# A change to a kernel

A Trainium2 kernel in raw Bass. Each change is traced through the code before it is run; then its result is given, and at the end why.

## The inputs

From the reference program:

~~~python
kernel_name = 'mk_early_fusion_d1_tok_img1024_r4_79979d'
~~~

The reference program's inputs, by name, type and shape:

~~~text
x: float32 [16, 3, 96, 96]
txt: float32 [16, 77, 256]
L0_tok_W: float32 [768, 256]
L0_tok_b: float32 [256]
L0_tok_cls_token: float32 [1, 1, 256]
L0_tok_pos_embedding: float32 [1, 37, 256]
L0_tok_gamma: float32 [256]
L0_tok_beta: float32 [256]
L0_attn_W_dq: float32 [128, 256]
L0_attn_W_uq: float32 [256, 128]
L0_attn_W_dkv: float32 [128, 256]
L0_attn_W_uk: float32 [256, 128]
L0_attn_W_uv: float32 [256, 128]
L0_attn_W_o: float32 [256, 256]
L0_ffn_w_gate: float32 [1024, 256]
L0_ffn_w_up: float32 [1024, 256]
L0_ffn_w_down: float32 [256, 1024]
~~~

## The kernel

This version passes the check below. Parts that the changes do not touch are left out, as marked.

~~~python
from contextlib import ExitStack
import concourse.bass as bass
from concourse import mybir
F32 = mybir.dt.float32
BF16 = mybir.dt.bfloat16
ALU = mybir.AluOpType
ACT = mybir.ActivationFunctionType
AX_X = mybir.AxisListType.X
P = 128
BATCH = 16
PAIRS = BATCH // 2
PATCH = 16
SIDE = 6
NPATCH = SIDE * SIDE
IMG = NPATCH + 1
TXT = 77
T = IMG + TXT
E = 256
EK = E // P
PK = 3 * PATCH * PATCH // P
B_AT = 64
ROWS = B_AT + IMG
HEADS = 16
HS = E // HEADS
LAT = 128
BANKS = 4
HPB = HEADS // BANKS
PARTS = 3
COPIES = 8
SHIFT = P - T
INNER = 1024
IK = INNER // P
HALF = INNER // 2
EPS = 1e-5
TINY = 1e-5
QMAX = 127.0
MAGIC = 1.5 * 2.0 ** 23
NEG = -1e30
def fusion_kernel(nc, patches, txt, tok_w, tok_b, cls, pos, gamma, beta, w_dq, w_uqT, w_dkv, w_uk,
                  w_uv, w_oT, w_gateT, w_upT, w_downT, identity, masks, out):
    with ExitStack() as ctx:
        def sb(name, shape, dt=F32):
            return ctx.enter_context(nc.sbuf_tensor(name, shape, dt))
        def psum(name, shape):
            return ctx.enter_context(nc.psum_tensor(name, shape, F32))
        def sem(name):
            return ctx.enter_context(nc.semaphore(name))
        ident = sb("ident", [P, P])
        ident_h = sb("ident_h", [P, P], BF16)
        picks = sb("picks", [P, BANKS + 1, P], BF16)
        mask_sb = sb("mask_sb", [P, 2, T], BF16)
        maxmask = sb("maxmask", [P, 2, HPB, T], BF16)
        w_emb = sb("w_emb", [P, PK, E])
        tokbias = sb("tokbias", [P, E])
        posrow = sb("posrow", [P, E])
# ... lines 56 to 58 left out
        uqT_sb = sb("uqT_sb", [P, E])
        dkv_sb = sb("dkv_sb", [P, E])
        uk_sb = sb("uk_sb", [P, EK, LAT])
        uv_sb = sb("uv_sb", [P, EK, LAT])
# ... lines 63 to 65 left out
        w_qkv = sb("w_qkv", [P, EK, 3 * E])
        wg_f = sb("wg_f", [P, EK * INNER])
        wu_f = sb("wu_f", [P, EK * INNER])
        wd_f = sb("wd_f", [P, IK * E])
        wg = sb("wg", [P, EK, INNER], BF16)
        wu = sb("wu", [P, EK, INNER], BF16)
        wd = sb("wd", [P, IK, E], BF16)
        ones = sb("ones", [P, P])
        eps_t = sb("eps_t", [P, 2])
        w_abs = sb("w_abs", [P, 4])
        w_mean = sb("w_mean", [P, 4])
        w_inv = sb("w_inv", [P, 4])
        w_fac = sb("w_fac", [P, 4])
        nhalf = sb("nhalf", [P, 2])
        h = sb("h", [P, BATCH, E])
        pat = sb("pat", [P, PK, ROWS])
        emb = sb("emb", [P, E])
        embn = sb("embn", [P, E])
        e_st = sb("e_st", [P, 6])
# ... lines 85 to 94 left out
        rest = sb("rest", [P, 2, 2 * E])
        stT = sb("stT", [P, 2, 2, 8 * T + SHIFT], BF16)
        vone = sb("vone", [P, 2, HEADS, HS + 1])
        nmax = sb("nmax", [P, HEADS])
        nmax_r = sb("nmax_r", [P, HEADS])
        nmax_p = sb("nmax_p", [P, HPB, BANKS, PARTS], BF16)
        prob = sb("prob", [P, BANKS, 4, T])
        rsum = sb("rsum", [P, HEADS])
        y = sb("y", [P, E])
# ... lines 104 to 114 left out
        ga = sb("ga", [P, 2, HALF])
        hid = sb("hid", [P, INNER])
        hq = sb("hq", [P, INNER])
        hqb = sb("hqb", [P, INNER], BF16)
        hT = sb("hT", [P, IK, T], BF16)
        res = sb("res", [P, 2, E])
        S_ps = psum("S_ps", [P, BANKS, 512])
        G_ps = psum("G_ps", [P, 512])
        U_ps = psum("U_ps", [P, 512])
        M0 = psum("M0", [P, 512])
        M1 = psum("M1", [P, 512])
        fT_ps = G_ps[:, :].bitcast(BF16)
        D_ps = U_ps[:, 0:E]
        emb_ps = M0[:, 0:E]
        St_ps = S_ps[:].rearrange("p j n -> p (j n)").bitcast(BF16).rearrange("p (j n) -> p j n", j=BANKS)
        M1_h = M1[:, :].bitcast(BF16)
        Y_ps = M0[:, 0:HEADS * (HS + 1)].rearrange("p (h d) -> p h d", h=HEADS)
        ld_const = sem("ld_const")
        ld_tok = sem("ld_tok")
        ld_row = sem("ld_row")
        ld_attn = sem("ld_attn")
        ld_ffn = sem("ld_ffn")
        ld_txt = sem("ld_txt")
        ld_pat = sem("ld_pat")
        stored = sem("stored")
        set_dve = sem("set_dve")
        set_pool = sem("set_pool")
        zero_rows = sem("zero_rows")
        wq_ps = sem("wq_ps")
        wq_sb = sem("wq_sb")
        keff_ps = sem("keff_ps")
        keff_sb = sem("keff_sb")
        wkv_ps = sem("wkv_ps")
        wkv_sb = sem("wkv_sb")
        wabs = sem("wabs")
        wsum = sem("wsum")
        wscale = sem("wscale")
        wstep = sem("wstep")
        wternary = sem("wternary")
        s_emb_ps = sem("s_emb_ps")
        s_emb = sem("s_emb")
        s_est = sem("s_est")
        s_emv = sem("s_emv")
        s_eve = sem("s_eve")
        s_ers = sem("s_ers")
        s_embn = sem("s_embn")
        s_embg = sem("s_embg")
# ... lines 162 to 201 left out
        s_ga = sem("s_ga")
        s_hid = sem("s_hid")
        s_hs = sem("s_hs")
        s_hq = sem("s_hq")
        s_hqb = sem("s_hqb")
        s_hT_ps = sem("s_hT_ps")
        s_hT = sem("s_hT")
        s_d_ps = sem("s_d_ps")
        s_res = sem("s_res")
        N_CONST, N_TOK, N_ROW, N_ATTN, N_FFN, N_TXT = 80, 16, 96, 96, 48, 48
        ZERO_ROWS = 2
        def hrow(i, x, a=0, b=T):
            return h[a:b, bass.ds(i * 2 + x, 1), :].rearrange("p o e -> p (o e)")
        block = ctx.enter_context(nc.Block())
        @block.sync
        def _(sp):
            sp.dma_start(pat[:], patches[0]).then_inc(ld_pat, 16)
            sp.dma_start(w_emb[:], tok_w.rearrange("(k p) e -> p k e", p=P)).then_inc(ld_tok, 16)
            sp.dma_start(ident[:], identity).then_inc(ld_const, 16)
            sp.dma_start(dq_sb[:], w_dq).then_inc(ld_attn, 16)
            sp.dma_start(uqT_sb[:], w_uqT).then_inc(ld_attn, 16)
            sp.dma_start(dkv_sb[:], w_dkv).then_inc(ld_attn, 16)
            sp.dma_start(uk_sb[:], w_uk.rearrange("(k p) e -> p k e", p=P)).then_inc(ld_attn, 16)
            sp.dma_start(uv_sb[:], w_uv.rearrange("(k p) e -> p k e", p=P)).then_inc(ld_attn, 16)
            sp.dma_start(oT_sb[:], w_oT.rearrange("(k p) e -> p k e", p=P)).then_inc(ld_attn, 16)
            sp.dma_start(wg_f[:].rearrange("p (k e) -> p k e", k=EK),
                         w_gateT.rearrange("(k p) e -> p k e", p=P)).then_inc(ld_ffn, 16)
            sp.dma_start(wu_f[:].rearrange("p (k e) -> p k e", k=EK),
                         w_upT.rearrange("(k p) e -> p k e", p=P)).then_inc(ld_ffn, 16)
            sp.dma_start(wd_f[:].rearrange("p (k e) -> p k e", k=IK),
                         w_downT.rearrange("(k p) e -> p k e", p=P)).then_inc(ld_ffn, 16)
            def load_patches(i):
                sp.wait_ge(s_emb_ps, i)
                sp.dma_start(pat[:], patches[bass.ds(i, 1)].rearrange("o p k r -> (o p) k r"))\
                    .then_inc(ld_pat, 16)
            def store(i):
                sp.wait_ge(s_res, i * 2 + 1)
                sp.dma_start(out[bass.ds(i * 2, 1)].rearrange("o t e -> (o t) e"), res[0:T, 0])\
                    .then_inc(stored, 16)
                sp.wait_ge(s_res, i * 2 + 2)
                o = out[bass.ds(i * 2 + 1, 1)].rearrange("o t e -> (o t) e")
                sp.dma_start(o[IMG:IMG + B_AT], res[0:B_AT, 1]).then_inc(stored, 16)
                sp.dma_start(o[0:IMG], res[B_AT:ROWS, 1]).then_inc(stored, 16)
                sp.dma_start(o[ROWS:T], res[ROWS:T, 1]).then_inc(stored, 16)
            load_patches(1)
            load_patches(2)
            with sp.Fori(1, PAIRS - 2) as i:
                load_patches(i + 2)
                store(i - 1)
            for i in range(PAIRS - 2, PAIRS + 1):
                store(i - 1)
            sp.wait_ge(stored, PAIRS * 64)
        @block.gpsimd
        def _(pool):
            pool.memset(tokbias[:], 0.0).then_inc(zero_rows, 1)
            pool.memset(posrow[:], 0.0).then_inc(zero_rows, 1)
            pool.memset(nhalf[:], -0.5).then_inc(set_pool, 1)
            pool.memset(ones[:], 1.0).then_inc(set_pool, 1)
            pool.memset(stT[:], 0.0).then_inc(set_pool, 1)
            pool.memset(vone[:], 1.0).then_inc(set_pool, 1)
            pool.memset(eps_t[:], EPS).then_inc(set_pool, 1)
            pool.wait_ge(set_pool, 5)
            def embed(i):
                pool.wait_ge(s_emv, i + 1)
                pool.tensor_tensor(e_ve[0:ROWS], e_mv[0:ROWS, 1:2], eps_t[0:ROWS, 0:1], ALU.add).then_inc(s_eve, 1)
                pool.wait_ge(s_eve, i + 1)
                pool.tensor_tensor(e_rs[0:ROWS], e_ve[0:ROWS], nhalf[0:ROWS, 0:1], ALU.pow).then_inc(s_ers, 1)
            def ln1(i):
                pool.wait_ge(s_amv, i * 2 + 2)
                pool.tensor_tensor(a_ve[0:T], a_mv[0:T, :, 1], eps_t[0:T], ALU.add).then_inc(s_ave, 1)
                pool.wait_ge(s_ave, i + 1)
                pool.tensor_tensor(a_rs[0:T], a_ve[0:T], nhalf[0:T], ALU.pow).then_inc(s_ars, 1)
            def part_c(i, x):
                n = i * 2 + x
                pool.wait_ge(s_partb, n * 2 + 2)
                r = rest[0:T, x].rearrange("p (s h o d) -> p s h o d", s=2, h=HEADS, o=1)
                pool.tensor_tensor(stk[0:T, x, 0, :, 6:8], r[:, 0].broadcast_to([T, HEADS, 2, HS]),
                                   stk[0:T, x, 0, :, 3:4].broadcast_to([T, HEADS, 2, HS]),
                                   ALU.subtract).then_inc(s_partc, 1)
                pool.tensor_tensor(stk[0:T, x, 1, :, 2:6:3], r[:, 1].broadcast_to([T, HEADS, 2, HS]),
                                   stk[0:T, x, 1, :, 1:2].broadcast_to([T, HEADS, 2, HS]),
                                   ALU.subtract).then_inc(s_partc, 1)
            def ln2(i, x):
                pool.wait_ge(s_fmv, i * 2 + x + 1)
                pool.tensor_tensor(f_ve[0:T], f_mv[0:T, 1:2], eps_t[0:T, 0:1], ALU.add).then_inc(s_fve, 1)
                pool.wait_ge(s_fve, i * 2 + x + 1)
                pool.tensor_tensor(f_rs[0:T], f_ve[0:T], nhalf[0:T, 0:1], ALU.pow).then_inc(s_frs, 1)
            def iteration(i, last=False):
                part_c(i, 0)
                part_c(i, 1)
                if i is not 0:
                    ln2(i - 1, 1)
                if not last:
                    embed(i + 1)
                    ln1(i + 1)
                ln2(i, 0)
            embed(0)
            ln1(0)
            iteration(0)
            with pool.Fori(1, PAIRS - 1) as i:
                iteration(i)
            iteration(PAIRS - 1, last=True)
            ln2(PAIRS - 1, 1)
        @block.scalar
        def _(act):
            act.dma_start(ident_h[:], masks[:, 0:P]).then_inc(ld_const, 16)
            act.dma_start(picks[:], masks[:, P:P * (BANKS + 2)].rearrange("p (m t) -> p m t", t=P)).then_inc(ld_const, 16)
            m = masks[:, P * (BANKS + 2):].rearrange("p (x m t) -> p x m t", x=2, t=T)
            act.dma_start(mask_sb[:], m[:, :, 0]).then_inc(ld_const, 16)
            act.dma_start(maxmask[:], m[:, :, 1:]).then_inc(ld_const, 16)
            act.wait_ge(zero_rows, ZERO_ROWS)
            for at in (0, B_AT):
                act.dma_start(tokbias[at:at + 1], cls[0]).then_inc(ld_row, 16)
                act.dma_start(tokbias[at + 1:at + IMG],
                              tok_b.rearrange("(o e) -> o e", o=1).broadcast_to([NPATCH, E])).then_inc(ld_row, 16)
                act.dma_start(posrow[at:at + IMG], pos[0]).then_inc(ld_row, 16)
            act.dma_start(gam[:], gamma.rearrange("(o e) -> o e", o=1).broadcast_to([P, E])).then_inc(ld_tok, 16)
            act.dma_start(bet[:], beta.rearrange("(o e) -> o e", o=1).broadcast_to([P, E])).then_inc(ld_tok, 16)
            hp = h[:].rearrange("p (i x) e -> p i x e", x=2)
            tp = txt.rearrange("(i x) t e -> t i x e", x=2)
            act.dma_start(hp[IMG:T, :, 0], tp[:, :, 0]).then_inc(ld_txt, 16)
            act.dma_start(hp[0:B_AT, :, 1], tp[0:B_AT, :, 1]).then_inc(ld_txt, 16)
            act.dma_start(hp[ROWS:T, :, 1], tp[B_AT:TXT, :, 1]).then_inc(ld_txt, 16)
            act.wait_ge(wq_ps, 1)
            act.activation(w_qkv[:, :, 0:E], G_ps[:].rearrange("p (k e) -> p k e", k=EK), ACT.Copy,
                           scale=HS ** -0.5).then_inc(wq_sb, 1)
            act.copy(wqT[:].rearrange("p k e -> p (k e)"), U_ps[:]).then_inc(wq_sb, 1)
            act.wait_ge(keff_ps, 1)
            act.copy(kv_eff[:], G_ps[:]).then_inc(keff_sb, 1)
            act.wait_ge(wkv_ps, 1)
            act.copy(w_qkv[:, 0, E:3 * E], U_ps[:]).then_inc(wkv_sb, 1)
            act.wait_ge(wkv_ps, 2)
            act.copy(w_qkv[:, 1, E:3 * E], G_ps[:]).then_inc(wkv_sb, 1)
            def evac_xnT(i):
                act.wait_ge(s_xnT_ps, i + 1)
                act.copy(xnT[:].rearrange("p k t -> p (k t)"), M0[:, 0:EK * 2 * T]).then_inc(s_xnT, 1)
            def part_a(i, x):
                act.wait_ge(s_qk_ps, i * 2 + x + 1)
                q = M1[0:T].rearrange("p (s h o d) -> p s h o d", s=2, h=HEADS, o=1)
                act.copy(stk[0:T, x, 0, :, 0:3], q[:, 0].broadcast_to([T, HEADS, 3, HS])).then_inc(s_parta, 1)
                act.copy(stk[0:T, x, 1, :, 0:7:3], q[:, 1].broadcast_to([T, HEADS, 3, HS])).then_inc(s_parta, 1)
            def part_b(i, x):
                act.wait_ge(s_rest, i * 2 + x + 1)
                r = rest[0:T, x].rearrange("p (s h o d) -> p s h o d", s=2, h=HEADS, o=1)
                act.copy(stk[0:T, x, 0, :, 3:6], r[:, 0].broadcast_to([T, HEADS, 3, HS])).then_inc(s_partb, 1)
                act.copy(stk[0:T, x, 1, :, 1:8:3], r[:, 1].broadcast_to([T, HEADS, 3, HS])).then_inc(s_partb, 1)
            def evac_stack(i, x):
                for n in range(4):
                    act.wait_ge(s_stk_ps, (i * 2 + x) * 4 + n + 1)
                    act.copy(stT[:, n % 2, n // 2, 0:8 * T], St_ps[:, n, 0:8 * T]).then_inc(s_stk, 1)
            def evac_max(i, x):
                act.wait_ge(s_nmT_ps, i * 2 + x + 1)
                act.copy(maxmask[0:BANKS * PARTS, x].rearrange("p c t -> p (c t)"),
                         M1_h[0:BANKS * PARTS, 0:HPB * T]).then_inc(s_nmT, 1)
            def evac_v(i):
                act.wait_ge(s_v_ps, i + 1)
                act.copy(vone[0:T, :, :, 0:HS],
                         M0[0:T].rearrange("p (x h d) -> p x h d", x=2, h=HEADS)).then_inc(s_v, 1)
            def exp(i, x):
                for n in range(2):
                    act.wait_ge(s_st_ps, (i * 2 + x) * 2 + n + 1)
                    if not (i is 0 and x == 0):
                        act.wait_ge(s_y_ps, i * 2 + x)
                    act.activation(prob[0:T, 2 * n:2 * n + 2].rearrange("p g c t -> p g (c t)"),
                                   S_ps[0:T, 2 * n:2 * n + 2, 0:4 * T], ACT.Exp).then_inc(s_prob, 1)
            def tanh(i, x, n):
                act.wait_ge(s_gu_ps, (i * 2 + x) * 2 + n + 1)
                act.activation(th[0:T, n], G_ps[0:T], ACT.Tanh, scale=xs[0:T, 2:3]).then_inc(s_th, 1)
            def evac_hT(i, x):
                act.wait_ge(s_hT_ps, i * 2 + x + 1)
                act.copy(hT[:].rearrange("p k t -> p (k t)"), fT_ps[:, 0:IK * T]).then_inc(s_hT, 1)
            def quant(i, x):
                act.wait_ge(s_hs, (i * 2 + x) * 5 + 4)
                act.activation(hq[0:T], hid[0:T], ACT.Copy, scale=hs[0:T, 4:5], bias=MAGIC).then_inc(s_hq, 1)
            def iteration(i, last=False):
                ffn = i is not 0
                part_b(i, 0)
                part_a(i, 1)
                if ffn:
                    tanh(i - 1, 0, 0)
                evac_v(i)
                part_b(i, 1)
                evac_stack(i, 0)
                if ffn:
                    tanh(i - 1, 0, 1)
                    quant(i - 1, 0)
                evac_max(i, 0)
                exp(i, 0)
                if ffn:
                    evac_hT(i - 1, 0)
                evac_stack(i, 1)
                if not last:
                    evac_xnT(i + 1)
                if ffn:
                    tanh(i - 1, 1, 0)
                    tanh(i - 1, 1, 1)
                evac_max(i, 1)
                exp(i, 1)
                if ffn:
                    quant(i - 1, 1)
                if not last:
                    part_a(i + 1, 0)
                if ffn:
                    evac_hT(i - 1, 1)
            evac_xnT(0)
            part_a(0, 0)
            iteration(0)
            with act.Fori(1, PAIRS - 1) as i:
                iteration(i)
            iteration(PAIRS - 1, last=True)
# ... lines 412 to 414 left out
                quant(PAIRS - 1, x)
                evac_hT(PAIRS - 1, x)
        @block.vector
        def _(dve):
            dve.wait_ge(ld_row, N_ROW)
            dve.tensor_tensor(tokbias[0:ROWS], tokbias[0:ROWS], posrow[0:ROWS], ALU.add).then_inc(set_dve, 1)
            def embed_stats(i):
                dve.wait_ge(s_emb_ps, i + 1)
                dve.tensor_tensor(emb[0:ROWS], emb_ps[0:ROWS], tokbias[0:ROWS], ALU.add).then_inc(s_emb, 1)
                dve.wait_ge(ld_txt, N_TXT)
                dve.wait_ge(s_emb, i + 1)
                dve.bn_stats(e_st[0:ROWS], emb[0:ROWS]).then_inc(s_est, 1)
                dve.wait_ge(ld_txt, N_TXT)
                dve.wait_ge(s_est, i + 1)
                dve.bn_aggr(e_mv[0:ROWS], e_st[0:ROWS]).then_inc(s_emv, 1)
            def embed_norm(i):
                dve.wait_ge(s_ers, i + 1)
                dve.tensor_scalar(embn[0:ROWS], emb[0:ROWS], e_mv[0:ROWS, 0:1], e_rs[0:ROWS, 0:1],
                                  ALU.subtract, ALU.mult).then_inc(s_embn, 1)
                dve.wait_ge(s_embn, i + 1)
                dve.tensor_tensor(emb[0:ROWS], embn[0:ROWS], gam[0:ROWS], ALU.mult).then_inc(s_embg, 1)
                dve.wait_ge(s_embg, i + 1)
                for x, at in ((0, 0), (1, B_AT)):
                    dve.tensor_tensor(hrow(i, x, at, at + IMG), emb[at:at + IMG], bet[at:at + IMG],
                                      ALU.add).then_inc(s_h[x], 1)
            def ln1_stats(i):
                for x in range(2):
                    dve.wait_ge(ld_txt, N_TXT)
                    dve.wait_ge(s_h[x], i + 1)
                    dve.bn_stats(a_st[0:T, x], hrow(i, x)).then_inc(s_ast[x], 1)
                for x in range(2):
                    dve.wait_ge(ld_txt, N_TXT)
                    dve.wait_ge(s_ast[x], i + 1)
                    dve.bn_aggr(a_mv[0:T, x], a_st[0:T, x]).then_inc(s_amv, 1)
            def ln1_norm(i):
                dve.wait_ge(s_ars, i + 1)
                if i is not 0:
                    dve.wait_ge(s_xnT_ps, i)
                for x in range(2):
                    dve.tensor_scalar(xn[0:T, x], hrow(i, x), a_mv[0:T, x, 0:1], a_rs[0:T, x:x + 1],
                                      ALU.subtract, ALU.mult).then_inc(s_xn, 1)
            def take_rest(i, x):
                n = i * 2 + x
                dve.wait_ge(s_parta, n * 2 + 2)
                dve.tensor_tensor(rest[0:T, x].rearrange("p (s h d) -> p s h d", s=2, h=HEADS),
                                  M1[0:T].rearrange("p (s h d) -> p s h d", s=2, h=HEADS),
                                  stk[0:T, x, :, :, 0], ALU.subtract).then_inc(s_rest, 1)
            def row_max(i, x):
                for j in range(BANKS):
                    dve.wait_ge(s_s_ps, (i * 2 + x) * 4 + j + 1)
                    dve.tensor_reduce(nmax[0:T, j * HPB:(j + 1) * HPB],
                                      S_ps[0:T, j, 0:HPB * T].rearrange("p (c k) -> p c k", c=HPB),
                                      AX_X, ALU.max, negate=True).then_inc(s_nmax, 1)
            def split_max(i, x):
                n = i * 2 + x
                dve.wait_ge(s_nmax, n * 4 + 4)
                whole = nmax[0:T].rearrange("p (j c) -> p j c", j=BANKS)
                left = nmax_r[0:T].rearrange("p (j c) -> p j c", j=BANKS)
                a, b, c = (nmax_p[0:T, :, :, k].rearrange("p c j -> p j c") for k in range(PARTS))
                dve.tensor_copy(a, whole).then_inc(s_nmp, 1)
                dve.wait_ge(s_nmp, n * 4 + 1)
                dve.tensor_tensor(left, whole, a, ALU.subtract).then_inc(s_nmp, 1)
                dve.wait_ge(s_nmp, n * 4 + 2)
                dve.tensor_copy(b, left).then_inc(s_nmp, 1)
                dve.wait_ge(s_nmp, n * 4 + 3)
                dve.tensor_tensor(c, left, b, ALU.subtract).then_inc(s_nmp, 1)
            def attn_out(i, x):
                dve.wait_ge(s_y_ps, i * 2 + x + 1)
                dve.reciprocal(rsum[0:T], Y_ps[0:T, :, HS]).then_inc(s_rsum, 1)
                dve.wait_ge(s_rsum, i * 2 + x + 1)
                dve.tensor_tensor(y[0:T].rearrange("p (h d) -> p h d", h=HEADS), Y_ps[0:T, :, 0:HS],
                                  rsum[0:T].rearrange("p (h o) -> p h o", o=1).broadcast_to([T, HEADS, HS]),
                                  ALU.mult).then_inc(s_y, 1)
                dve.wait_ge(s_y, i * 2 + x + 1)
                dve.tensor_tensor(hrow(i, x), hrow(i, x), y[0:T], ALU.add).then_inc(s_h2, 1)
            def ln2_stats(i, x):
                n = i * 2 + x
                dve.wait_ge(ld_txt, N_TXT)
                dve.wait_ge(s_h2, n + 1)
                dve.bn_stats(f_st[0:T], hrow(i, x)).then_inc(s_fst, 1)
                dve.wait_ge(ld_txt, N_TXT)
                dve.wait_ge(s_fst, n + 1)
                dve.bn_aggr(f_mv[0:T], f_st[0:T]).then_inc(s_fmv, 1)
            def ffn_in(i, x):
                n = i * 2 + x
                dve.wait_ge(s_frs, n + 1)
                dve.tensor_scalar(fx[0:T], hrow(i, x), f_mv[0:T, 0:1], f_rs[0:T, 0:1],
                                  ALU.subtract, ALU.mult).then_inc(s_fx, 1)
                dve.wait_ge(s_fx, n + 1)
                dve.tensor_reduce(xs[0:T, 0:1], fx[0:T], AX_X, ALU.max, apply_absolute_value=True).then_inc(s_xs, 1)
# ... lines 505 to 507 left out
                dve.reciprocal(xs[0:T, 4:5], xs[0:T, 1:2]).then_inc(s_xs, 1)
                dve.tensor_scalar(xs[0:T, 2:3], xs[0:T, 1:2], w_fac[0:T, 0:1], None, ALU.mult).then_inc(s_xs, 1)
                dve.tensor_scalar(xs[0:T, 3:4], xs[0:T, 1:2], xs[0:T, 1:2], w_fac[0:T, 1:2],
                                  ALU.mult, ALU.mult).then_inc(s_xs, 1)
                dve.wait_ge(s_xs, n * 6 + 3)
                dve.tensor_scalar(xs[0:T, 5:6], xs[0:T, 4:5], QMAX, None, ALU.mult).then_inc(s_xs, 1)
                dve.wait_ge(s_xs, n * 6 + 6)
                dve.tensor_scalar(fq[0:T], fx[0:T], xs[0:T, 5:6], MAGIC, ALU.mult, ALU.add).then_inc(s_fq, 1)
                dve.wait_ge(s_fq, n + 1)
                dve.tensor_scalar(fqb[0:T], fq[0:T], MAGIC, None, ALU.subtract).then_inc(s_fqb, 1)
            def evac_fxT(i, x):
                dve.wait_ge(s_fxT_ps, i * 2 + x + 1)
                dve.tensor_copy(fxT[:].rearrange("p k t -> p (k t)"), fT_ps[:, 0:EK * T]).then_inc(s_fxT, 1)
            def gate_up(i, x, n):
                c = (i * 2 + x) * 2 + n
                dve.wait_ge(s_th, c + 1)
                dve.scalar_tensor_tensor(ga[0:T, n], th[0:T, n], 1.0, G_ps[0:T], ALU.add, ALU.mult).then_inc(s_ga, 1)
                dve.wait_ge(s_ga, c + 1)
                dve.tensor_tensor(hid[0:T, n * HALF:(n + 1) * HALF], ga[0:T, n], U_ps[0:T],
                                  ALU.mult).then_inc(s_hid, 1)
            def hidden_scale(i, x):
                n = i * 2 + x
                dve.wait_ge(s_hid, n * 2 + 2)
                dve.tensor_reduce(hs[0:T, 0:1], hid[0:T], AX_X, ALU.max, apply_absolute_value=True).then_inc(s_hs, 1)
                dve.wait_ge(s_hs, n * 5 + 1)
                dve.tensor_scalar(hs[0:T, 1:2], hs[0:T, 0:1], xs[0:T, 3:4], TINY, ALU.mult, ALU.max).then_inc(s_hs, 1)
                dve.wait_ge(s_hs, n * 5 + 2)
                dve.reciprocal(hs[0:T, 2:3], hs[0:T, 1:2]).then_inc(s_hs, 1)
                dve.wait_ge(s_hs, n * 5 + 3)
                dve.tensor_scalar(hs[0:T, 4:5], hs[0:T, 2:3], xs[0:T, 3:4], QMAX, ALU.mult, ALU.mult).then_inc(s_hs, 1)
                dve.tensor_scalar(hs[0:T, 5:6], hs[0:T, 1:2], w_fac[0:T, 2:3], None, ALU.mult).then_inc(s_hs, 1)
            def hidden_int(i, x):
                n = i * 2 + x
                dve.wait_ge(s_hq, n + 1)
                dve.tensor_scalar(hqb[0:T], hq[0:T], MAGIC, None, ALU.subtract).then_inc(s_hqb, 1)
            def ffn_out(i, x):
                n = i * 2 + x
                dve.wait_ge(s_d_ps, n + 1)
                dve.wait_ge(s_hs, n * 5 + 5)
                if i is not 0:
                    dve.wait_ge(stored, i * 64)
                dve.scalar_tensor_tensor(res[0:T, x], D_ps[0:T], hs[0:T, 5:6], hrow(i, x),
                                         ALU.mult, ALU.add).then_inc(s_res, 1)
            dve.wait_ge(set_dve, 1)
            dve.wait_ge(ld_tok, 3 * 16)
            embed_stats(0)
            embed_norm(0)
            dve.wait_ge(ld_txt, N_TXT)
            ln1_stats(0)
            ln1_norm(0)
            take_rest(0, 0)
            def weight_scales():
                dve.wait_ge(ld_ffn, N_FFN)
                for n, w in enumerate((wg_f, wu_f, wd_f)):
                    dve.tensor_reduce(w_abs[:, n:n + 1], w[:], AX_X, ALU.add, apply_absolute_value=True).then_inc(wabs, 1)
                dve.wait_ge(wsum, 1)
                dve.tensor_scalar(w_mean[:, 0:3], U_ps[:, 0:3], 1.0 / (E * INNER), TINY, ALU.mult, ALU.max).then_inc(wscale, 1)
                dve.wait_ge(wscale, 1)
                dve.reciprocal(w_inv[:, 0:3], w_mean[:, 0:3]).then_inc(wscale, 1)
                dve.tensor_scalar(w_fac[:, 0:1], w_mean[:, 0:1], 0.5 / QMAX, None, ALU.mult).then_inc(wscale, 1)
                dve.tensor_scalar(w_fac[:, 1:2], w_mean[:, 0:1], w_mean[:, 1:2], 0.5 / QMAX / QMAX,
                                  ALU.mult, ALU.mult).then_inc(wscale, 1)
                dve.tensor_scalar(w_fac[:, 2:3], w_mean[:, 2:3], 1.0 / QMAX, None, ALU.mult).then_inc(wscale, 1)
            def ternary(n, w, wt):
                flat = wt[:].rearrange("p k e -> p (k e)")
                dve.wait_ge(wscale, 5)
                dve.tensor_scalar(w[:], w[:], w_inv[:, n:n + 1], MAGIC, ALU.mult, ALU.add).then_inc(wstep, 1)
                dve.wait_ge(wstep, 2 * n + 1)
                dve.tensor_scalar(flat, w[:], MAGIC, 1.0, ALU.subtract, ALU.min).then_inc(wstep, 1)
                dve.wait_ge(wstep, 2 * n + 2)
                dve.tensor_scalar(flat, flat, -1.0, None, ALU.max).then_inc(wternary, 1)
            def iteration(i, last=False):
                ffn = i is not 0
                if ffn:
                    evac_fxT(i - 1, 0)
                    attn_out(i - 1, 1)
                    ln2_stats(i - 1, 1)
                take_rest(i, 1)
                if ffn:
                    gate_up(i - 1, 0, 0)
                else:
                    weight_scales()
                row_max(i, 0)
                split_max(i, 0)
                if ffn:
                    gate_up(i - 1, 0, 1)
                    hidden_scale(i - 1, 0)
                    ffn_in(i - 1, 1)
                    hidden_int(i - 1, 0)
                if not last:
                    embed_stats(i + 1)
                if ffn:
                    evac_fxT(i - 1, 1)
                else:
                    ternary(0, wg_f, wg)
                if not last:
                    embed_norm(i + 1)
                    ln1_stats(i + 1)
                if ffn:
                    ffn_out(i - 1, 0)
                else:
                    ternary(1, wu_f, wu)
                if not last:
                    ln1_norm(i + 1)
                if ffn:
                    gate_up(i - 1, 1, 0)
                row_max(i, 1)
                split_max(i, 1)
                if ffn:
                    gate_up(i - 1, 1, 1)
                attn_out(i, 0)
                if ffn:
                    hidden_scale(i - 1, 1)
                ln2_stats(i, 0)
                if ffn:
                    hidden_int(i - 1, 1)
                else:
                    ternary(2, wd_f, wd)
                if not last:
                    take_rest(i + 1, 0)
                ffn_in(i, 0)
                if ffn:
                    ffn_out(i - 1, 1)
            iteration(0)
# ... lines 632 to 650 left out
        def _(pe):
            def transpose_xn(i):
                pe.wait_ge(s_xn, i * 2 + 2)
                pe.wait_ge(s_emb, i + 1)
                for x in range(2):
                    for k in range(EK):
                        mm = pe.transpose(M0[:, (k * 2 + x) * T:(k * 2 + x + 1) * T],
                                          xn[0:T, x, k * P:(k + 1) * P], ident[0:T, 0:T])
                mm.then_inc(s_xnT_ps, 1)
            def project_qk(i, x):
                if x == 0:
                    pe.wait_ge(s_xnT, i + 1)
                    if i is not 0:
                        pe.wait_ge(s_nmT, i * 2)
                else:
                    pe.wait_ge(s_rest, i * 2 + 1)
                for k in range(EK):
                    mm = pe.matmul(M1[0:T], xnT[:, k, x * T:(x + 1) * T], w_qkv[:, k, 0:2 * E],
                                   start=k == 0, stop=k == EK - 1)
                mm.then_inc(s_qk_ps, 1)
            def project_v(i):
                if i is not 0:
                    pe.wait_ge(s_y, i * 2)
                for x in range(2):
                    for k in range(EK):
                        mm = pe.matmul(M0[0:T, x * E:(x + 1) * E], xnT[:, k, x * T:(x + 1) * T],
                                       w_qkv[:, k, 2 * E:3 * E], start=k == 0, stop=k == EK - 1)
                mm.then_inc(s_v_ps, 1)
            def stack(i, x):
                n = i * 2 + x
                pe.wait_ge(s_partc, n * 2 + 2)
                for m in range(4):
                    if m % 2 == 0 and not (i is 0 and x == 0):
                        pe.wait_ge(s_prob, n * 2 - 1 + m // 2)
                    for hd in range(8):
                        mm = pe.transpose(St_ps[:, m, hd * T:(hd + 1) * T],
                                          stk[0:T, x, m % 2, m // 2 * 8 + hd].rearrange("p g d -> p (g d)"),
                                          ident_h[0:T, 0:T])
                    mm.then_inc(s_stk_ps, 1)
            def scores(i, x):
                for j in range(BANKS):
                    if j % 2 == 0:
                        pe.wait_ge(s_stk, (i * 2 + x) * 4 + j + 2)
                    pe.matmul(S_ps[:, j, 0:HPB * T], picks[:, BANKS],
                              mask_sb[:, x:x + 1].broadcast_to([P, HPB, T]), start=True, stop=False)
                    for c in range(HPB):
                        at = (j % 2 * HPB + c) * T
                        mm = pe.matmul(S_ps[:, j, c * T:(c + 1) * T], stT[:, 0, j // 2, at:at + P], stT[:, 1, j // 2, at:at + T],
                                       start=False, stop=c == HPB - 1)
                    mm.then_inc(s_s_ps, 1)
            def scores_T(i, x):
                for j in range(BANKS):
                    pe.wait_ge(s_nmax, (i * 2 + x) * 4 + j + 1)
                    for c in range(HPB):
                        at = (j % 2 * HPB + c) * T
                        pe.matmul(S_ps[:, j, c * T:(c + 1) * T], stT[:, 1, j // 2, at:at + P], stT[:, 0, j // 2, at:at + T],
                                  start=c == 0, stop=False)
            def transpose_max(i, x):
                pe.wait_ge(s_nmp, (i * 2 + x) * 4 + 4)
                for c in range(HPB):
                    mm = pe.transpose(M1_h[0:BANKS * PARTS, c * T:(c + 1) * T],
                                      nmax_p[0:T, c].rearrange("p j k -> p (j k)"), ident_h[0:T, 0:T])
                mm.then_inc(s_nmT_ps, 1)
            def add_max_mask(i, x):
                pe.wait_ge(s_nmT, i * 2 + x + 1)
                for j in range(BANKS):
                    mm = pe.matmul(S_ps[:, j, 0:HPB * T], picks[:, j],
                                   maxmask[:, x].rearrange("p c t -> p (c t)"), start=False, stop=True)
                    if j % 2:
                        mm.then_inc(s_st_ps, 1)
            def values(i, x, last=False):
                pe.wait_ge(s_prob, (i * 2 + x) * 2 + 2)
                pe.wait_ge(s_v, i + 1)
                if not last:
                    pe.wait_ge(s_xnT, i + 2)
                if x == 1:
                    pe.wait_ge(s_y, i * 2 + 1)
                for hd in range(HEADS):
                    mm = pe.matmul(Y_ps[0:T, hd], prob[0:T, hd // HPB, hd % HPB], vone[0:T, x, hd],
                                   start=True, stop=True)
                mm.then_inc(s_y_ps, 1)
            def embed(i, a=0, b=PK):
                if a == 0:
                    pe.wait_ge(ld_pat, (i + 1) * 16)
                    if i is not 0:
                        pe.wait_ge(s_v, i)
                for k in range(a, b):
                    mm = pe.matmul(emb_ps[0:ROWS], pat[:, k], w_emb[:, k], start=k == 0, stop=k == PK - 1)
                if b == PK:
                    mm.then_inc(s_emb_ps, 1)
            def transpose_fx(i, x):
                n = i * 2 + x
                pe.wait_ge(s_fqb, n + 1)
                if not (i is 0 and x == 0):
                    pe.wait_ge(s_hT, n)
                for k in range(EK):
                    mm = pe.transpose(fT_ps[:, k * T:(k + 1) * T], fqb[0:T, k * P:(k + 1) * P], ident_h[0:T, 0:T])
                mm.then_inc(s_fxT_ps, 1)
            def gate_up(i, x, n):
                c = (i * 2 + x) * 2 + n
                if n == 0:
                    pe.wait_ge(s_fxT, i * 2 + x + 1)
                    if not (i is 0 and x == 0):
                        pe.wait_ge(s_res, i * 2 + x)
                else:
                    pe.wait_ge(s_hid, c)
                for ps, w in ((G_ps, wg), (U_ps, wu)):
                    for k in range(EK):
                        mm = pe.matmul(ps[0:T], fxT[:, k], w[:, k, n * HALF:(n + 1) * HALF],
                                       start=k == 0, stop=k == EK - 1)
                mm.then_inc(s_gu_ps, 1)
            def transpose_hid(i, x):
                pe.wait_ge(s_hqb, i * 2 + x + 1)
                for k in range(IK):
                    mm = pe.transpose(fT_ps[:, k * T:(k + 1) * T], hqb[0:T, k * P:(k + 1) * P], ident_h[0:T, 0:T])
                mm.then_inc(s_hT_ps, 1)
            def down(i, x):
                pe.wait_ge(s_hT, i * 2 + x + 1)
                for k in range(IK):
                    mm = pe.matmul(D_ps[0:T], hT[:, k], wd[:, k], start=k == 0, stop=k == IK - 1)
                mm.then_inc(s_d_ps, 1)
            pe.wait_ge(ld_tok, 3 * 16)
            embed(0)
            pe.wait_ge(ld_const, N_CONST)
            pe.wait_ge(ld_attn, N_ATTN)
            for o in range(EK):
                pe.matmul(G_ps[:, o * E:(o + 1) * E], dq_sb[:, o * P:(o + 1) * P], uqT_sb[:], start=True, stop=True)
            for o in range(EK):
                mm = pe.matmul(U_ps[:, o * E:(o + 1) * E], uqT_sb[:, o * P:(o + 1) * P], dq_sb[:], start=True, stop=True)
            mm.then_inc(wq_ps, 1)
            pe.wait_ge(wq_sb, 2)
# ... lines 782 to 786 left out
            pe.wait_ge(keff_sb, 1)
            for k, ps in enumerate((U_ps, G_ps)):
                pe.matmul(ps[:], dkv_sb[:, k * P:(k + 1) * P], kv_eff[:], start=True, stop=True).then_inc(wkv_ps, 1)
            pe.wait_ge(set_pool, 5)
            transpose_xn(0)
            pe.wait_ge(wkv_sb, 2)
            project_qk(0, 0)
            def iteration(i, last=False):
                ffn = i is not 0
                project_qk(i, 1)
                if ffn:
                    gate_up(i - 1, 0, 0)
                project_v(i)
                stack(i, 0)
                if ffn:
                    gate_up(i - 1, 0, 1)
                else:
                    pe.wait_ge(wabs, 3)
                    pe.matmul(U_ps[:, 0:3], ones[:], w_abs[:, 0:3], start=True, stop=True).then_inc(wsum, 1)
                scores(i, 0)
                if not last:
                    embed(i + 1, 0, 2)
                scores_T(i, 0)
                pe.wait_ge(s_rest, i * 2 + 2)
                transpose_max(i, 0)
                if not last:
                    embed(i + 1, 2, 4)
                add_max_mask(i, 0)
                if ffn:
                    transpose_hid(i - 1, 0)
                if not last:
                    embed(i + 1, 4, PK)
                if ffn:
                    down(i - 1, 0)
                    transpose_fx(i - 1, 1)
                stack(i, 1)
                if ffn:
                    gate_up(i - 1, 1, 0)
                if not last:
                    transpose_xn(i + 1)
                scores(i, 1)
                if ffn:
                    gate_up(i - 1, 1, 1)
                values(i, 0, last)
                scores_T(i, 1)
                transpose_max(i, 1)
                add_max_mask(i, 1)
                if not last:
                    project_qk(i + 1, 0)
                if ffn:
                    transpose_hid(i - 1, 1)
                values(i, 1, last)
                if ffn:
                    down(i - 1, 1)
                transpose_fx(i, 0)
# ... lines 842 to 853 left out
def kernel(x, txt, L0_tok_W, L0_tok_b, L0_tok_cls_token, L0_tok_pos_embedding, L0_tok_gamma, L0_tok_beta,
# ... lines 855 to 867 left out
    masks = np.zeros((P, P * (BANKS + 2) + 2 * (1 + HPB) * T), ml_dtypes.bfloat16)
# ... lines 869 to 873 left out
    for n, o in enumerate((order, order_b)):
# ... lines 875 to 877 left out
        masks[SHIFT:P, at + T:at + (1 + HPB) * T] = np.tile(m.T, (1, HPB))
# ... lines 879 to 887 left out
    args = {k: nc.dram_tensor(k, v.shape, mybir.dt.from_np(v.dtype), kind="ExternalInput").ap()
            for k, v in arrays.items()}
    out = nc.dram_tensor("out", (BATCH, T, E), F32, kind="ExternalOutput").ap()
# ... lines 891 to 894 left out
~~~

## The check

Each version is built for the chip and then run in the instruction-level simulator with its race detector on. The run must end, and the outputs must be finite and agree with the reference within bounds. A version can fail by a data race, a semaphore race, a deadlock, NaN or inf, wrong values, a read of memory that it has not written, or a refusal by the build. The simulator fills memory that was never written with NaN and refuses most reads of bytes that still belong to an earlier tile.

## Change 1, to the kernel above

~~~diff
--- before.py
+++ after.py
@@ -72,6 +72,7 @@
         wd = sb("wd", [P, IK, E], BF16)
         ones = sb("ones", [P, P])
         eps_t = sb("eps_t", [P, 2])
+        scratch = sb("scratch", [P, EK * INNER], BF16)
         w_abs = sb("w_abs", [P, 4])
         w_mean = sb("w_mean", [P, 4])
         w_inv = sb("w_inv", [P, 4])
@@ -130,10 +131,12 @@
         M1_h = M1[:, :].bitcast(BF16)
         Y_ps = M0[:, 0:HEADS * (HS + 1)].rearrange("p (h d) -> p h d", h=HEADS)
         ld_const = sem("ld_const")
+        ld_emb = sem("ld_emb")
         ld_tok = sem("ld_tok")
         ld_row = sem("ld_row")
         ld_attn = sem("ld_attn")
         ld_ffn = sem("ld_ffn")
+        ld_txt_first = sem("ld_txt_first")
         ld_txt = sem("ld_txt")
         ld_pat = sem("ld_pat")
         stored = sem("stored")
@@ -149,6 +152,7 @@
         wabs = sem("wabs")
         wsum = sem("wsum")
         wscale = sem("wscale")
+        wround = sem("wround")
         wstep = sem("wstep")
         wternary = sem("wternary")
         s_emb_ps = sem("s_emb_ps")
@@ -208,7 +212,7 @@
         s_hT = sem("s_hT")
         s_d_ps = sem("s_d_ps")
         s_res = sem("s_res")
-        N_CONST, N_TOK, N_ROW, N_ATTN, N_FFN, N_TXT = 80, 16, 96, 96, 48, 48
+        N_CONST, N_EMB, N_TOK, N_ROW, N_ATTN, N_FFN, N_TXT = 80, 16, 32, 96, 96, 48, 48
         ZERO_ROWS = 2
         def hrow(i, x, a=0, b=T):
             return h[a:b, bass.ds(i * 2 + x, 1), :].rearrange("p o e -> p (o e)")
@@ -216,14 +220,13 @@
         @block.sync
         def _(sp):
             sp.dma_start(pat[:], patches[0]).then_inc(ld_pat, 16)
-            sp.dma_start(w_emb[:], tok_w.rearrange("(k p) e -> p k e", p=P)).then_inc(ld_tok, 16)
-            sp.dma_start(ident[:], identity).then_inc(ld_const, 16)
+            sp.dma_start(w_emb[:], tok_w.rearrange("(k p) e -> p k e", p=P)).then_inc(ld_emb, 16)
             sp.dma_start(dq_sb[:], w_dq).then_inc(ld_attn, 16)
             sp.dma_start(uqT_sb[:], w_uqT).then_inc(ld_attn, 16)
-            sp.dma_start(dkv_sb[:], w_dkv).then_inc(ld_attn, 16)
             sp.dma_start(uk_sb[:], w_uk.rearrange("(k p) e -> p k e", p=P)).then_inc(ld_attn, 16)
             sp.dma_start(uv_sb[:], w_uv.rearrange("(k p) e -> p k e", p=P)).then_inc(ld_attn, 16)
             sp.dma_start(oT_sb[:], w_oT.rearrange("(k p) e -> p k e", p=P)).then_inc(ld_attn, 16)
+            sp.dma_start(dkv_sb[:], w_dkv).then_inc(ld_attn, 16)
             sp.dma_start(wg_f[:].rearrange("p (k e) -> p k e", k=EK),
                          w_gateT.rearrange("(k p) e -> p k e", p=P)).then_inc(ld_ffn, 16)
             sp.dma_start(wu_f[:].rearrange("p (k e) -> p k e", k=EK),
@@ -257,7 +260,7 @@
             pool.memset(posrow[:], 0.0).then_inc(zero_rows, 1)
             pool.memset(nhalf[:], -0.5).then_inc(set_pool, 1)
             pool.memset(ones[:], 1.0).then_inc(set_pool, 1)
-            pool.memset(stT[:], 0.0).then_inc(set_pool, 1)
+            pool.memset(stT[:, :, :, 8 * T:], 0.0).then_inc(set_pool, 1)
             pool.memset(vone[:], 1.0).then_inc(set_pool, 1)
             pool.memset(eps_t[:], EPS).then_inc(set_pool, 1)
             pool.wait_ge(set_pool, 5)
@@ -304,11 +307,14 @@
             ln2(PAIRS - 1, 1)
         @block.scalar
         def _(act):
+            act.dma_start(ident[:], identity).then_inc(ld_const, 16)
             act.dma_start(ident_h[:], masks[:, 0:P]).then_inc(ld_const, 16)
-            act.dma_start(picks[:], masks[:, P:P * (BANKS + 2)].rearrange("p (m t) -> p m t", t=P)).then_inc(ld_const, 16)
-            m = masks[:, P * (BANKS + 2):].rearrange("p (x m t) -> p x m t", x=2, t=T)
-            act.dma_start(mask_sb[:], m[:, :, 0]).then_inc(ld_const, 16)
-            act.dma_start(maxmask[:], m[:, :, 1:]).then_inc(ld_const, 16)
+            hp = h[:].rearrange("p (i x) e -> p i x e", x=2)
+            tp = txt.rearrange("(i x) t e -> t i x e", x=2)
+            def load_text(a, b, loaded):
+                act.dma_start(hp[IMG:T, a:b, 0], tp[:, a:b, 0]).then_inc(loaded, 16)
+                act.dma_start(hp[0:B_AT, a:b, 1], tp[0:B_AT, a:b, 1]).then_inc(loaded, 16)
+                act.dma_start(hp[ROWS:T, a:b, 1], tp[B_AT:TXT, a:b, 1]).then_inc(loaded, 16)
             act.wait_ge(zero_rows, ZERO_ROWS)
             for at in (0, B_AT):
                 act.dma_start(tokbias[at:at + 1], cls[0]).then_inc(ld_row, 16)
@@ -317,11 +323,12 @@
                 act.dma_start(posrow[at:at + IMG], pos[0]).then_inc(ld_row, 16)
             act.dma_start(gam[:], gamma.rearrange("(o e) -> o e", o=1).broadcast_to([P, E])).then_inc(ld_tok, 16)
             act.dma_start(bet[:], beta.rearrange("(o e) -> o e", o=1).broadcast_to([P, E])).then_inc(ld_tok, 16)
-            hp = h[:].rearrange("p (i x) e -> p i x e", x=2)
-            tp = txt.rearrange("(i x) t e -> t i x e", x=2)
-            act.dma_start(hp[IMG:T, :, 0], tp[:, :, 0]).then_inc(ld_txt, 16)
-            act.dma_start(hp[0:B_AT, :, 1], tp[0:B_AT, :, 1]).then_inc(ld_txt, 16)
-            act.dma_start(hp[ROWS:T, :, 1], tp[B_AT:TXT, :, 1]).then_inc(ld_txt, 16)
+            load_text(0, 1, ld_txt_first)
+            act.dma_start(picks[:], masks[:, P:P * (BANKS + 2)].rearrange("p (m t) -> p m t", t=P)).then_inc(ld_const, 16)
+            m = masks[:, P * (BANKS + 2):].rearrange("p (x m t) -> p x m t", x=2, t=T)
+            act.dma_start(mask_sb[:], m[:, :, 0]).then_inc(ld_const, 16)
+            act.dma_start(maxmask[:], m[:, :, 1:]).then_inc(ld_const, 16)
+            load_text(1, PAIRS, ld_txt)
             act.wait_ge(wq_ps, 1)
             act.activation(w_qkv[:, :, 0:E], G_ps[:].rearrange("p (k e) -> p k e", k=EK), ACT.Copy,
                            scale=HS ** -0.5).then_inc(wq_sb, 1)
@@ -373,6 +380,12 @@
             def quant(i, x):
                 act.wait_ge(s_hs, (i * 2 + x) * 5 + 4)
                 act.activation(hq[0:T], hid[0:T], ACT.Copy, scale=hs[0:T, 4:5], bias=MAGIC).then_inc(s_hq, 1)
+            def sum_abs(n, w):
+                act.wait_ge(ld_ffn, N_FFN)
+                act.activation(scratch[:], w[:], ACT.Abs, accum_out=w_abs[:, n:n + 1]).then_inc(wabs, 1)
+            def round_weights(n, w):
+                act.wait_ge(wscale, 5)
+                act.activation(w[:], w[:], ACT.Copy, scale=w_inv[:, n:n + 1], bias=MAGIC).then_inc(wround, 1)
             def iteration(i, last=False):
                 ffn = i is not 0
                 part_b(i, 0)
@@ -385,20 +398,28 @@
                 if ffn:
                     tanh(i - 1, 0, 1)
                     quant(i - 1, 0)
+                else:
+                    sum_abs(0, wg_f)
                 evac_max(i, 0)
                 exp(i, 0)
                 if ffn:
                     evac_hT(i - 1, 0)
+                else:
+                    round_weights(0, wg_f)
                 evac_stack(i, 1)
                 if not last:
                     evac_xnT(i + 1)
                 if ffn:
                     tanh(i - 1, 1, 0)
                     tanh(i - 1, 1, 1)
+                else:
+                    round_weights(1, wu_f)
                 evac_max(i, 1)
                 exp(i, 1)
                 if ffn:
                     quant(i - 1, 1)
+                else:
+                    round_weights(2, wd_f)
                 if not last:
                     part_a(i + 1, 0)
                 if ffn:
@@ -421,10 +442,10 @@
             def embed_stats(i):
                 dve.wait_ge(s_emb_ps, i + 1)
                 dve.tensor_tensor(emb[0:ROWS], emb_ps[0:ROWS], tokbias[0:ROWS], ALU.add).then_inc(s_emb, 1)
-                dve.wait_ge(ld_txt, N_TXT)
+                dve.wait_ge(ld_row, N_ROW)
                 dve.wait_ge(s_emb, i + 1)
                 dve.bn_stats(e_st[0:ROWS], emb[0:ROWS]).then_inc(s_est, 1)
-                dve.wait_ge(ld_txt, N_TXT)
+                dve.wait_ge(ld_row, N_ROW)
                 dve.wait_ge(s_est, i + 1)
                 dve.bn_aggr(e_mv[0:ROWS], e_st[0:ROWS]).then_inc(s_emv, 1)
             def embed_norm(i):
@@ -438,12 +459,13 @@
                     dve.tensor_tensor(hrow(i, x, at, at + IMG), emb[at:at + IMG], bet[at:at + IMG],
                                       ALU.add).then_inc(s_h[x], 1)
             def ln1_stats(i):
+                texts = ld_txt_first if i is 0 else ld_txt
                 for x in range(2):
-                    dve.wait_ge(ld_txt, N_TXT)
+                    dve.wait_ge(texts, N_TXT)
                     dve.wait_ge(s_h[x], i + 1)
                     dve.bn_stats(a_st[0:T, x], hrow(i, x)).then_inc(s_ast[x], 1)
                 for x in range(2):
-                    dve.wait_ge(ld_txt, N_TXT)
+                    dve.wait_ge(texts, N_TXT)
                     dve.wait_ge(s_ast[x], i + 1)
                     dve.bn_aggr(a_mv[0:T, x], a_st[0:T, x]).then_inc(s_amv, 1)
             def ln1_norm(i):
@@ -549,16 +571,15 @@
                 dve.scalar_tensor_tensor(res[0:T, x], D_ps[0:T], hs[0:T, 5:6], hrow(i, x),
                                          ALU.mult, ALU.add).then_inc(s_res, 1)
             dve.wait_ge(set_dve, 1)
-            dve.wait_ge(ld_tok, 3 * 16)
+            dve.wait_ge(ld_tok, N_TOK)
             embed_stats(0)
             embed_norm(0)
-            dve.wait_ge(ld_txt, N_TXT)
             ln1_stats(0)
             ln1_norm(0)
             take_rest(0, 0)
             def weight_scales():
                 dve.wait_ge(ld_ffn, N_FFN)
-                for n, w in enumerate((wg_f, wu_f, wd_f)):
+                for n, w in ((1, wu_f), (2, wd_f)):
                     dve.tensor_reduce(w_abs[:, n:n + 1], w[:], AX_X, ALU.add, apply_absolute_value=True).then_inc(wabs, 1)
                 dve.wait_ge(wsum, 1)
                 dve.tensor_scalar(w_mean[:, 0:3], U_ps[:, 0:3], 1.0 / (E * INNER), TINY, ALU.mult, ALU.max).then_inc(wscale, 1)
@@ -570,11 +591,9 @@
                 dve.tensor_scalar(w_fac[:, 2:3], w_mean[:, 2:3], 1.0 / QMAX, None, ALU.mult).then_inc(wscale, 1)
             def ternary(n, w, wt):
                 flat = wt[:].rearrange("p k e -> p (k e)")
-                dve.wait_ge(wscale, 5)
-                dve.tensor_scalar(w[:], w[:], w_inv[:, n:n + 1], MAGIC, ALU.mult, ALU.add).then_inc(wstep, 1)
-                dve.wait_ge(wstep, 2 * n + 1)
+                dve.wait_ge(wround, n + 1)
                 dve.tensor_scalar(flat, w[:], MAGIC, 1.0, ALU.subtract, ALU.min).then_inc(wstep, 1)
-                dve.wait_ge(wstep, 2 * n + 2)
+                dve.wait_ge(wstep, n + 1)
                 dve.tensor_scalar(flat, flat, -1.0, None, ALU.max).then_inc(wternary, 1)
             def iteration(i, last=False):
                 ffn = i is not 0
@@ -598,23 +617,23 @@
                     embed_stats(i + 1)
                 if ffn:
                     evac_fxT(i - 1, 1)
-                else:
-                    ternary(0, wg_f, wg)
                 if not last:
                     embed_norm(i + 1)
                     ln1_stats(i + 1)
                 if ffn:
                     ffn_out(i - 1, 0)
-                else:
-                    ternary(1, wu_f, wu)
                 if not last:
                     ln1_norm(i + 1)
+                if not ffn:
+                    ternary(0, wg_f, wg)
                 if ffn:
                     gate_up(i - 1, 1, 0)
                 row_max(i, 1)
                 split_max(i, 1)
                 if ffn:
                     gate_up(i - 1, 1, 1)
+                else:
+                    ternary(1, wu_f, wu)
                 attn_out(i, 0)
                 if ffn:
                     hidden_scale(i - 1, 1)
@@ -769,7 +788,7 @@
                 for k in range(IK):
                     mm = pe.matmul(D_ps[0:T], hT[:, k], wd[:, k], start=k == 0, stop=k == IK - 1)
                 mm.then_inc(s_d_ps, 1)
-            pe.wait_ge(ld_tok, 3 * 16)
+            pe.wait_ge(ld_emb, N_EMB)
             embed(0)
             pe.wait_ge(ld_const, N_CONST)
             pe.wait_ge(ld_attn, N_ATTN)
~~~

### Trace

1. Hunks in order.
- `scratch` [P, 2048] BF16 is new, 4096 bytes per partition.
- Semaphores `ld_emb`, `ld_txt_first` and `wround` are new.
- Constants: `N_EMB` is 16 and `N_TOK` is 32.
- sync: `w_emb` increments `ld_emb`; `ident` leaves this queue; `dkv_sb` is issued last of the attention weights.
- gpsimd: the `stT` memset covers only columns `8 * T:`.
- scalar DMAs: `ident` is added, the text load is split into pair 0 and pairs 1..7, and the mask loads move later.
- scalar compute: `sum_abs(0, wg_f)` and three `round_weights` are added in iteration 0.
- vector: the waits in `embed_stats` and `ln1_stats` change, `weight_scales` reduces only two matrices, `ternary` loses its first operation, and its calls move.
- tensor: the first wait is on `ld_emb`.

2. Space. `scratch` adds 4 KiB. The large printed buffers are `h` 16 KiB, three float weights 24 KiB, three BF16 weights 12 KiB, `stT` 7408 bytes, `prob` 7296, `w_qkv` and `w_emb` 6 KiB each. Together with the rest they stay well below the roughly 208 KiB that the Trainium skill's SBUF page gives as usable, so growth is small.

3. DMA counts. `ld_const`: `ident`, `ident_h`, `picks`, `mask_sb`, `maxmask` give 80, equal to `N_CONST`. `ld_attn`: dq, uqT, uk, uv, oT, dkv give 96. `ld_tok`: `gam`, `bet` give 32, equal to the vector wait. `ld_emb` gets 16. `ld_txt_first` and `ld_txt` get 48 each. `ld_row` stays at 96. Every wait asks for the full total, so partial completions of several DMAs cannot satisfy one early.

4. Does anyone read `w_emb` without its wait? The only printed reader is `embed` on the tensor engine, after `pe.wait_ge(ld_emb, N_EMB)`. `gam` and `bet` are read only in `embed_norm`, after `dve.wait_ge(ld_tok, N_TOK)`. `ident` is read by `transpose_xn(0)`, after `pe.wait_ge(ld_const, N_CONST)`.

5. Does the shrunken memset leave NaN in `stT`? The last dimension is 8*114+14 = 926. The widest read is at = 7*114 = 798, to 798+128 = 926. Columns 0..911 come from `evac_stack`, which writes all 128 partitions, since each transpose yields "g d" = 8*16 rows. Columns 912..925 come from the memset. `scores(0, 0)` at j = 0 waits `s_stk` >= 2, which covers n = 0, 1, that is both stacks of half 0; at j = 2 it waits for 4, half 1. The tail is covered by `pe.wait_ge(set_pool, 5)`, still five increments. No unwritten column is read.

6. Text and `h`. `load_text(0, 1, ...)` writes pair 0; `ln1_stats(0)` has literal 0, so it waits `ld_txt_first` >= 48. `iteration(0)` calls `ln1_stats(1)`, so `i is 0` is false and it waits `ld_txt` >= 48. Inside the loop the register also selects `ld_txt`. `ln1_norm(0)` follows on the same engine after those waits.

7. Can `embed_norm` collide with a text DMA now that `embed_stats` no longer waits for text? `embed_norm(0)` writes partitions 0..36 of slot 0 and 64..100 of slot 1. The text goes to 37..113 of slot 0, and to 0..63 and 101..113 of slot 1. `embed_norm(1)` also runs before any wait on `ld_txt`, with slots 2 and 3. The DMA writes 37..113 of slots 2, 4, ... and 0..63, 101..113 of slots 3, 5, .... The bytes are disjoint. The interleaved slots would overlap only by bounding box, and the three text DMAs already interleave that way with one another, unordered. Closed. `emb` itself still rests on `s_emb` and `s_est`.

8. `sum_abs`. It reads `wg_f` after `ld_ffn` >= 48 and writes `scratch`, which nobody reads, and `w_abs[:, 0:1]` in F32. Both full operands are [P, 2048] in SBUF. The ScalarE page lists abs as a filler function in every set and an accumulator output of fp32 results, so rounding of `scratch` to BF16 does not enter the sum. The vector engine writes columns 1 and 2. `wabs` gets 1 + 2 = 3, and the tensor engine waits for exactly 3, so two engines sharing the semaphore cannot satisfy the wait early.

9. In-place rounding. `round_weights` waits `wscale` >= 5, all from the vector engine. The reductions of `wu_f` and `wd_f` precede it through `wabs`, the tensor engine, `wsum` and `wscale`; so does `sum_abs`. `w_inv` is the second of the five increments. The Copy with a pointer scale and `bias=MAGIC` is the form `quant` uses. One fused rounding replaces multiply then add, a difference only at last-bit ties.

10. `ternary`. For n = 0, 1, 2 it waits `wround` >= 1, 2, 3, incremented only by ACT in that order. `wstep` now gets one increment per call, and the waits are 1, 2, 3. The same-engine read of `flat` is therefore waited for. `wternary` still totals 3.

11. Does `w_fac` lose its order, now that the vector engine never waits for `wscale` 5? `ffn_in(0, 0)` reads `w_fac` after `ternary(0..2)`. Their `wround` waits can pass only after ACT saw `wscale` >= 5. The dependency holds through ACT. Part of `ffn_in` is left out, but its position is printed.

12. Cycle search, first part. The tensor engine blocks on `wabs` 3 after `stack(0, 0)`. ACT reaches `sum_abs` after `evac_stack(0, 0)`, which needs only that stack. `part_b(0, 1)` needs `take_rest(0, 1)`, which the vector engine does before `weight_scales`. So `wabs` reaches 3, then `wsum` 1, then `wscale` 5.

13. Second part. `embed_stats(1)` needs `embed(1, 4, PK)`, behind `add_max_mask(0, 0)`, behind `evac_max(0, 0)`, which follows `sum_abs`. `ternary(0)` needs `round_weights(0)`, after `exp(0, 0)`, whose scores are complete by then. `transpose_xn(1)` needs `s_xn` 4 from `ln1_norm(1)`, issued before `ternary(0)`. It feeds `evac_xnT(1)` and then `round_weights(1)`.

14. Third part. `ternary(1)` sits after `split_max(0, 1)`, and `round_weights(1)` sits before `evac_max(0, 1)`, so neither waits for the other's successor. `attn_out(0, 0)` needs `values(0, 0)`, with `s_prob` 2 and `s_xnT` 2 both available. `ternary(2)` needs `round_weights(2)` after `exp(0, 1)`. That needs `s_y_ps` 1 and `s_st_ps` 4; the latter follows `split_max(0, 1)`, already issued. `take_rest(1, 0)` waits for `part_a(1, 0)`, which comes just after `round_weights(2)`. No cycle appears.

15. Middle and last trips. All new compute is in the `else` of `if ffn`, so trips 1..7 add none. For pair 7 `ln1_stats` waits on an `ld_txt` already at 48. The tensor tail and host packing are partly left out; no printed count they could use changes, `wternary` included.

16. Forecast. No fault is established. The riskiest new access is ACT overwriting `wu_f` and `wd_f` in place, closed by `act.wait_ge(wscale, 5)`. Residual doubt lies with the builder's view of a BF16 output beside `accum_out`, and with weights near a rounding tie. The version is expected to pass.

Verdict before the run: it passes the check (chance of passing: 88 in 100).

### Result

The version passed the check.

## Why change 1 passed

A near version failed with a semaphore race:

~~~text
SemaphoreRace: DVE (I-572) waits for semaphore $106 ld_txt >= 48, which can be met by Activation (I-253) (incremented it to 16), Activation (I-254) (incremented it to 32), Activation (I-255) (incremented it to 48) and also by Activation (I-259) (incremented it to 64), Activation (I-260) (incremented it to 80), Activation (I-261) (incremented it to 96): on hardware the wait may pass after either.
~~~

From that version to this one (the hunks that bear on the fault; 3 others are left out):

~~~diff
--- before.py
+++ after.py
@@ -137,4 +137,5 @@
         ld_attn = sem("ld_attn")
         ld_ffn = sem("ld_ffn")
+        ld_txt_first = sem("ld_txt_first")
         ld_txt = sem("ld_txt")
         ld_pat = sem("ld_pat")
@@ -212,6 +213,5 @@
         s_d_ps = sem("s_d_ps")
         s_res = sem("s_res")
-        N_CONST, N_EMB, N_TOK, N_ROW, N_ATTN, N_FFN, N_TXT = 80, 16, 32, 96, 96, 48, 96
-        N_TXT_FIRST = 48
+        N_CONST, N_EMB, N_TOK, N_ROW, N_ATTN, N_FFN, N_TXT = 80, 16, 32, 96, 96, 48, 48
         ZERO_ROWS = 2
         def hrow(i, x, a=0, b=T):
@@ -312,8 +312,8 @@
             hp = h[:].rearrange("p (i x) e -> p i x e", x=2)
             tp = txt.rearrange("(i x) t e -> t i x e", x=2)
-            def load_text(a, b):
-                act.dma_start(hp[IMG:T, a:b, 0], tp[:, a:b, 0]).then_inc(ld_txt, 16)
-                act.dma_start(hp[0:B_AT, a:b, 1], tp[0:B_AT, a:b, 1]).then_inc(ld_txt, 16)
-                act.dma_start(hp[ROWS:T, a:b, 1], tp[B_AT:TXT, a:b, 1]).then_inc(ld_txt, 16)
+            def load_text(a, b, loaded):
+                act.dma_start(hp[IMG:T, a:b, 0], tp[:, a:b, 0]).then_inc(loaded, 16)
+                act.dma_start(hp[0:B_AT, a:b, 1], tp[0:B_AT, a:b, 1]).then_inc(loaded, 16)
+                act.dma_start(hp[ROWS:T, a:b, 1], tp[B_AT:TXT, a:b, 1]).then_inc(loaded, 16)
             act.wait_ge(zero_rows, ZERO_ROWS)
             for at in (0, B_AT):
@@ -324,10 +324,10 @@
             act.dma_start(gam[:], gamma.rearrange("(o e) -> o e", o=1).broadcast_to([P, E])).then_inc(ld_tok, 16)
             act.dma_start(bet[:], beta.rearrange("(o e) -> o e", o=1).broadcast_to([P, E])).then_inc(ld_tok, 16)
-            load_text(0, 1)
+            load_text(0, 1, ld_txt_first)
             act.dma_start(picks[:], masks[:, P:P * (BANKS + 2)].rearrange("p (m t) -> p m t", t=P)).then_inc(ld_const, 16)
             m = masks[:, P * (BANKS + 2):].rearrange("p (x m t) -> p x m t", x=2, t=T)
             act.dma_start(mask_sb[:], m[:, :, 0]).then_inc(ld_const, 16)
             act.dma_start(maxmask[:], m[:, :, 1:]).then_inc(ld_const, 16)
-            load_text(1, PAIRS)
+            load_text(1, PAIRS, ld_txt)
             act.wait_ge(wq_ps, 1)
             act.activation(w_qkv[:, :, 0:E], G_ps[:].rearrange("p (k e) -> p k e", k=EK), ACT.Copy,
@@ -460,11 +460,11 @@
                                       ALU.add).then_inc(s_h[x], 1)
             def ln1_stats(i):
-                n_txt = N_TXT_FIRST if i is 0 else N_TXT
+                texts = ld_txt_first if i is 0 else ld_txt
                 for x in range(2):
-                    dve.wait_ge(ld_txt, n_txt)
+                    dve.wait_ge(texts, N_TXT)
                     dve.wait_ge(s_h[x], i + 1)
                     dve.bn_stats(a_st[0:T, x], hrow(i, x)).then_inc(s_ast[x], 1)
                 for x in range(2):
-                    dve.wait_ge(ld_txt, n_txt)
+                    dve.wait_ge(texts, N_TXT)
                     dve.wait_ge(s_ast[x], i + 1)
                     dve.bn_aggr(a_mv[0:T, x], a_st[0:T, x]).then_inc(s_amv, 1)
~~~

The easiest place to break was the split of the text load. Both groups of three DMAs are issued from the scalar queue with no wait between them, and `ln1_stats(0)` must read pair 0 only after its own three have landed.

In the near version both groups incremented `ld_txt`, and the first wait was `dve.wait_ge(ld_txt, n_txt)` with 48 of an eventual 96. The message says that DVE I-572 waiting for 48 can be met by I-253, I-254, I-255 and also by I-259, I-260, I-261. I-572 is likely one of the waits of `ln1_stats(0)`.

The Trainium skill's DMA page gives the rule: a DMA raises its semaphore in parts, as up to 16 engines finish, so early parts of a later DMA can fill the count of an earlier one. `bn_stats` could then read rows of `h` not yet loaded; that outcome is not run on a chip.

Here `load_text(0, 1, ld_txt_first)` and `load_text(1, PAIRS, ld_txt)` use separate semaphores. `texts = ld_txt_first if i is 0 else ld_txt` picks the matching one, and each wait of 48 equals the whole total 3 * 16. The waits on `ld_const`, `ld_emb`, `ld_tok`, `ld_row`, `ld_attn` and `ld_ffn` are full totals too: 80, 16, 32, 96, 96 and 48.

Three further hunks between the versions are not printed; the message names only the `ld_txt` wait and its increments.

The trace in hindsight. The forecast was right. Step 3 decided it: two totals of 48 on two semaphores, with every wait on the semaphores it lists asking for the full total. Step 6 matched each trip of `ln1_stats` to its semaphore. Its words "Every wait asks for the full total" are too wide: the tensor engine waits for `(i + 1) * 16` on `ld_pat`, which is safe because `load_patches(i)` first waits `s_emb_ps` >= i, so the earlier patch load has landed before the next is issued. The pass settles, for the build and simulator, the doubt of step 16 about a BF16 `scratch` beside `accum_out`, and shows the values stay within bounds despite the rounding change of step 9. Step 11 placed `ffn_in` from its printed call although part of its body is left out, and step 15 relied on a tensor tail left out in part.

To carry over. When one batch of DMAs is split so that a consumer can start on the first part, check that the early wait is the full total of a semaphore that only that part's DMAs increment, or that the later DMAs are ordered after that wait or after the completions it counts, because otherwise a later DMA's partial completions can fill a shared count.
